# A change to a kernel

A Trainium2 kernel in raw Bass. Each change is traced through the code before it is run; then its result is given, and at the end why.

## The inputs

From the reference program:

~~~python
kernel_name = 'mk_hybrid_d1_jaxref_r8_ab92a6'
~~~

The reference program's inputs, by name, type and shape:

~~~text
L0_attn_a_x: float32 [8, 512, 128]
L0_attn_a_norm_w: float32 [128]
L0_attn_a_in_proj_W: float32 [128, 772]
L0_attn_a_conv_W: float32 [4, 512]
L0_attn_a_conv_b: float32 [512]
L0_attn_a_dt_bias: float32 [4]
L0_attn_a_A_log: float32 [4]
L0_attn_a_D: float32 [4]
L0_attn_a_gnorm_w: float32 [256]
L0_attn_a_zero_W: float32 [128, 256]
L0_attn_a_one_W: float32 [128, 256]
L0_attn_a_fusion_W: float32 [768, 128]
L0_attn_b_Wqkv_w: float32 [384, 128]
L0_attn_b_Wqkv_b: float32 [384]
L0_attn_b_out_w: float32 [128, 128]
L0_attn_b_out_b: float32 [128]
L0_attn_b_distance_decay: float32 [1]
L0_ffn_wqkv: float32 [2, 128, 1536]
L0_ffn_q_scale: float32 [2, 64]
L0_ffn_k_scale: float32 [2, 64]
L0_ffn_wo: float32 [2, 512, 128]
L0_ffn_ln_g: float32 [2, 128]
L0_ffn_ln_b: float32 [2, 128]
L0_ffn_w1: float32 [2, 128, 682]
L0_ffn_b1: float32 [2, 682]
L0_ffn_w2: float32 [2, 341, 128]
L0_ffn_b2: float32 [2, 128]
~~~

## The kernel

This version passes the check below. Parts that the changes do not touch are left out, as marked.

~~~python
import numpy as np
import concourse.bass as bass
from concourse import mybir
F32 = mybir.dt.float32
BF16 = mybir.dt.bfloat16
ALU = mybir.AluOpType
ACT = mybir.ActivationFunctionType
AX = mybir.AxisListType
P = 128
B, L = 8, 512
TPS = L // P
NT = B * TPS
# ... lines 13 to 97 left out
def hybrid_block(nc, a, out):
    from contextlib import ExitStack
    ctx = ExitStack()
    with ctx:
# ... lines 102 to 104 left out
        store = ctx.enter_context(nc.sbuf_tensor("store", [P, 52000], F32))
        mem = Arena(store)
        bank = [ctx.enter_context(nc.psum_tensor(f"bank{i}", [P, 512], F32)) for i in range(8)]
        X = mem.take(NT, P)
# ... lines 109 to 169 left out
        S = mem.take(4, TPS, L)
# ... lines 171 to 224 left out
        qk_done, v_done, sq_done = sem("qk_done"), sem("v_done"), sem("sq_done")
        ss_done, norm_done = sem("ss_done"), sem("norm_done")
        rot_done, add_done, roped_done = sem("rot_done"), sem("add_done"), sem("roped_done")
# ... lines 228 to 315 left out
            meet(act, 1)
            act.wait_ge(wT_done, 1)
            nc.scalar.activation(wqkvT[:, :, :].rearrange("p i n -> p (i n)"), bank[0][:, 0:3 * P], ACT.Copy)
            nc.scalar.activation(outT[:, :], bank[0][:, 3 * P:4 * P], ACT.Copy)
            act.wait_ge(dd_step, 2)
            dist = turned[:, :, :].rearrange("p i n -> p (i n)")[:, 0:2 * L - P]
            nc.scalar.activation(dist, dist, ACT.Exp, scale=straight[:, 1, 2:3]).then_inc(dd_step, 1)
            act.wait_ge(dd_step, 3)
            nc.scalar.activation(decay[:, :], dist, ACT.Copy, scale=float(1.0 / np.sqrt(np.float32(DA))))
            meet(act, 2)
        def start_dve(dve):
            meet(dve, 1)
            dve.wait_ge(prep_w, 16 * PREP_LOADS)
            nc.vector.tensor_scalar(straight[:, 1, 1:2], straight[:, 1, 0:1], -1.0, None, ALU.mult).then_inc(dd_step, 1)
            dve.wait_ge(dd_step, 1)
            nc.vector.tensor_tensor(straight[:, 1, 2:3], straight[:, 1, 0:1], straight[:, 1, 1:2], ALU.min).then_inc(dd_step, 1)
            meet(dve, 2)
        def end_sp(sp):
            sp.dma_start(out.rearrange("b (t p) d -> p (b t) d", p=P), X[:, :, :]).then_inc(stored, 16)
            sp.wait_ge(stored, 16)
            sp.wait_ge(attn_w, 16 * ATTN_LOADS * ATTN_ROUNDS)
            sp.wait_ge(ff_w, 16 * FF_LOADS * ATTN_ROUNDS)
        def load_attn(sp, l):
            sp.dma_start(wqkv, a["L0_ffn_wqkv"][bass.ds(l, 1), :, :].rearrange("o p n -> (o p) n")).then_inc(attn_w, 16)
            sp.dma_start(wo, a["L0_ffn_wo"][bass.ds(l, 1), :, :].rearrange("o (b p) n -> p (o b) n", p=P)).then_inc(attn_w, 16)
            for i, name in enumerate(("q_scale", "k_scale")):
                sp.dma_start(qk_scale[:, i, :], a[f"L0_ffn_{name}"][bass.ds(l, 1), :].to_broadcast([P, DH])).then_inc(attn_w, 16)
        def load_ff(sp, l):
            sp.dma_start(w1, a["L0_ffn_w1"][bass.ds(l, 1), :, :].rearrange("o p n -> (o p) n")).then_inc(ff_w, 16)
            sp.dma_start(w2[:, 0:2, :], a["L0_ffn_w2"][bass.ds(l, 1), 0:2 * P, :].rearrange("o (b p) n -> p (o b) n", p=P)).then_inc(ff_w, 16)
            n = HB[2][1]
            sp.dma_start(w2[0:n, 2, :], a["L0_ffn_w2"][bass.ds(l, 1), 2 * P:HID, :].rearrange("o p n -> (o p) n")).then_inc(ff_w, 16)
            sp.dma_start(w2[n:n + 1, 2, :], a["L0_ffn_b2"][bass.ds(l, 1), :]).then_inc(ff_w, 16)
            for i, name in enumerate(("ln_g", "ln_b")):
                sp.dma_start(ln_gb[:, i:i + 1], a[f"L0_ffn_{name}"][bass.ds(l, 1), :].rearrange("o p -> p o")).then_inc(ff_w, 16)
            for half in range(2):
                at = half * HID
                sp.dma_start(b1[:, half, 0:2], a["L0_ffn_b1"][bass.ds(l, 1), at:at + 2 * P].rearrange("o (b p) -> p (o b)", p=P)).then_inc(ff_w, 16)
                sp.dma_start(b1[0:n, half, 2:3], a["L0_ffn_b1"][bass.ds(l, 1), at + 2 * P:at + HID].rearrange("o p -> p o")).then_inc(ff_w, 16)
        def transformer_sp(sp, call, meets):
            def shift_values(q, j):
                n = 4 * q + j
                sp.wait_ge(v_ready, n + 2)
                sp.dma_start(VA[WIN:P, j, :], V[0:WIN, j, :]).then_inc(va_in[j], 16)
                if j < TPS - 1:
                    sp.wait_ge(o_done, n + SLOTS - 2)
                    sp.dma_start(VA[0:WIN, j + 1, :], V[WIN:P, j, :]).then_inc(va_in[j], 16)
            def stage_shifted(s, q, j):
                sp.wait_ge(xT_done, 4 * q + j + 1)
                y = Y[:, bass.ds(4 * s + j, 1), :].rearrange("p o d -> p (o d)")
                sp.dma_start(yq[:, j, 0:64], y[:, 0:64]).then_inc(y_in[j], 16)
                sp.dma_start(yq[1:P, j, 64:P], y[0:P - 1, 64:P]).then_inc(y_in[j], 16)
                if j:
                    y = Y[:, bass.ds(4 * s + j - 1, 1), :].rearrange("p o d -> p (o d)")
                    sp.dma_start(yq[0:1, j, 64:P], y[P - 1:P, 64:P]).then_inc(y_in[j], 16)
            with sp.Fori(0, DEPTH) as l:
                q0 = l * B + call * SEQS
                for j in range(TPS):
                    stage_shifted(0, q0, j)
                with sp.Fori(0, B - 1) as s:
                    for j in range(TPS):
                        stage_shifted(s + 1, q0 + s + 1, j)
                        shift_values(q0 + s, j)
                for j in range(TPS):
                    shift_values(q0 + (B - 1), j)
                meet(sp, l * 2 + meets + 1)
                hold(sp)
                load_attn(sp, 1 - l)
                meet(sp, l * 2 + meets + 2)
                hold(sp)
                load_ff(sp, 1 - l)
        def transformer_pe(pe, call, meets):
            def x_transpose(q, j, first):
                pe.wait_ge(y_in[j], (48 if j else 32) * (q + 1))
                if not first:
                    pe.wait_ge(v_ready, 4 * q + j)
                nc.tensor.transpose(bank[2][:, j * P:(j + 1) * P], yq[:, j, :], ident).then_inc(xT_done, 1)
            def project_qk(q, j, i):
                if i == 0:
                    pe.wait_ge(hT_ready, 4 * q + j + 1)
# ... lines 396 to 411 stand in the diff
                    for b in range(PAIRS):
                        last = nc.tensor.transpose(bank[5 + i][:, b * P:(b + 1) * P], roped[:, i, b * P:(b + 1) * P], ident)
                    last.then_inc(qkT_done, 1)
            def scores(q, j):
                n2 = 8 * q + 2 * j
                pe.wait_ge(qT_ready, n2 + 2)
                pe.wait_ge(exp_done, n2 + 2)
                hold(pe)
                for e in range(2):
                    rows = slice(e * DH, (e + 1) * DH)
                    for half in range(2):
                        first = 1 if j == 0 and half == 0 else 0
                        nc.tensor.matmul(bank[3 + e][half * WIN:(half + 1) * WIN, :], ident_b[rows, rows],
                                         band_b[rows, first, :, :].rearrange("p b w -> p (b w)"),
                                         start=True, stop=False, skip_group_check=True)
                for b in range(PAIRS):
                    for e in range(2):
                        rows = slice(e * DH, (e + 1) * DH)
                        for half in range(2):
                            last = nc.tensor.matmul(bank[3 + e][half * WIN:(half + 1) * WIN, b * P:(b + 1) * P],
                                                    qT[rows, b, half * WIN:(half + 1) * WIN],
                                                    kT[rows, b, j * P + half * WIN:(j + 1) * P + half * WIN],
                                                    start=False, stop=(b == PAIRS - 1), skip_group_check=True)
                        if b == PAIRS - 1:
                            last.then_inc(sim_done, 1)
            def prob_transpose(q, j, e, more):
                n2 = 8 * q + 2 * j
                pe.wait_ge(exp_done, n2 + e + 3)
                if more:
                    pe.wait_ge(qT_ready, n2 + e + 3)
                for b in range(PAIRS):
                    last = nc.tensor.transpose(bank[5 + e][:, b * P:(b + 1) * P], prob[:, e, b, :], ident)
                last.then_inc(pT_done, 1)
            def weigh_values(q, j):
                n2 = 8 * q + 2 * j
                pe.wait_ge(wo_added, 4 * q + j + 1)
                pe.wait_ge(va_in[j], (32 if j < TPS - 1 else 16) * (q + 1))
                for e in range(2):
                    pe.wait_ge(pT_ready, n2 + e + 1)
                    for b in range(PAIRS):
                        h = 2 * b + e
                        for half, v in ((0, VA), (1, V)):
                            last = nc.tensor.matmul(bank[7][half * WIN:(half + 1) * WIN, h * DH:(h + 1) * DH],
                                                    probT[:, e, b, half * WIN:(half + 1) * WIN], v[:, j, h * DH:(h + 1) * DH],
                                                    start=True, stop=True, skip_group_check=True)
                last.then_inc(o_done, 1)
            def o_transpose(q, j):
                pe.wait_ge(onorm_ready, 4 * q + j + 1)
                for b in range(PAIRS):
                    last = nc.tensor.transpose(bank[7][:, b * P:(b + 1) * P], onorm[:, b * P:(b + 1) * P], ident)
                last.then_inc(oT_done, 1)
            def project_out(q, j):
                pe.wait_ge(oT_ready, 4 * q + j + 1)
                for b in range(PAIRS):
                    last = nc.tensor.matmul(bank[7][:, 0:P], oT[:, b, :], wo[:, b, :],
                                            start=(b == 0), stop=(b == PAIRS - 1))
                last.then_inc(wo_done, 1)
            def attention_sequence(q, before, more):
                for j in range(TPS):
                    prev = (q, j - 1) if j else (q - 1, TPS - 1)
                    has_prev = before or j > 0
                    nxt = (q, j + 1) if j < 3 else (q + 1, 0)
                    ahead = (q, 3) if j == 0 else (q + 1, j - 1)
                    has_next, has_ahead = more or j < 3, more or j == 0
# ... lines 476 to 485 stand in the diff
                    if has_ahead:
                        project_qk(*ahead, 0)
                    if has_prev:
                        project_out(*prev)
# ... lines 490 to 497 stand in the diff
                    last = nc.tensor.transpose(bank[0][:, j * P:(j + 1) * P], yseq[:, j * P:(j + 1) * P], ident)
                last.then_inc(fxT_done, 1)
            def ff_back(q):
                pe.wait_ge(fT_ready, 2 * q + 2)
                for j in range(TPS):
                    last = nc.tensor.transpose(bank[1][:, j * P:(j + 1) * P], fT[:, j * P:(j + 1) * P], ident)
                last.then_inc(fback_done, 1)
            def ff_normed(q):
                pe.wait_ge(fn_ready, q + 1)
                for j in range(TPS):
                    last = nc.tensor.transpose(bank[2][:, j * P:(j + 1) * P], fn[:, j, :], ident)
                last.then_inc(fnT_done, 1)
            def ff_up(q, i, odd):
                at, n = HB[i]
                if i == 0:
                    pe.wait_ge(fnT_ready, q + 1)
                pe.wait_ge(hidden_ready, 3 * q + i + 1)
                for half in (1, 0):
                    to = bank[3 + 2 * ((odd + i) % 2) + half][0:n, :]
                    nc.tensor.matmul(to, w1[:, half * HID + at:half * HID + at + n], fnT[:, odd, :],
                                     start=True, stop=True).then_inc(up_done, 1)
            def ff_down(q):
                pe.wait_ge(down_added, q + 1)
                pe.wait_ge(hidden_ready, 3 * q + 5)
                for j in range(TPS):
                    for i in range(3):
                        last = nc.tensor.matmul(bank[7][:, j * P:(j + 1) * P], hidden[:, i, j * P:(j + 1) * P],
                                                w2[:, i, :], start=(i == 0), stop=(i == 2))
                last.then_inc(down_done, 1)
            def ff_round(q, odd, more):
                if more:
                    ff_norm_in(q + 1)
                ff_up(q, 0, odd)
                if more:
                    ff_back(q + 1)
                ff_up(q, 1, odd)
                ff_up(q, 2, odd)
                if more:
                    ff_normed(q + 1)
                ff_down(q)
            with pe.Fori(0, DEPTH) as l:
                q0 = l * B + call * SEQS
                pe.wait_ge(attn_w, (l + (call * DEPTH + 1)) * (16 * ATTN_LOADS))
# ... lines 541 to 550 stand in the diff
                attention_sequence(q0 + (B - 1), True, False)
                weigh_values(q0 + (B - 1), TPS - 1)
                o_transpose(q0 + (B - 1), TPS - 1)
                project_out(q0 + (B - 1), TPS - 1)
                meet(pe, l * 2 + meets + 1)
                pe.wait_ge(ff_w, (l + (call * DEPTH + 1)) * (16 * FF_LOADS))
                ff_norm_in(q0)
                ff_back(q0)
                ff_normed(q0)
                with pe.Fori(0, B - 2, 2) as s:
                    ff_round(q0 + s, 0, True)
                    ff_round(q0 + s + 1, 1, True)
                ff_round(q0 + (B - 2), 0, True)
                ff_round(q0 + (B - 1), 1, False)
                meet(pe, l * 2 + meets + 2)
        def transformer_act(act, call, meets):
            def squares(q, j):
                n = 4 * q + j
                for i in range(2):
                    act.wait_ge(qk_done, 2 * n + i + 1)
                    if i == 0:
                        act.wait_ge(ss_done, n + 1)
                    nc.scalar.activation(sq[:, i, :], bank[i][:, :], ACT.Square).then_inc(sq_done, 1)
            def copy_v(q, j):
                n = 4 * q + j
                act.wait_ge(v_done, n + 1)
                act.wait_ge(o_done, n + 1)
                nc.scalar.activation(V[:, j, :], bank[2][:, :], ACT.Copy).then_inc(v_ready, 1)
            def copy_qkT(q, j):
                n2 = 8 * q + 2 * j
                act.wait_ge(qkT_done, n2 + 3)
                nc.scalar.activation(qT[:, :, :].rearrange("p b t -> p (b t)"), bank[5][:, :], ACT.Copy).then_inc(qT_ready, 1)
                act.wait_ge(qkT_done, n2 + 4)
                nc.scalar.activation(kT[:, :, WIN + j * P:WIN + (j + 1) * P], bank[6][:, :].rearrange("p (b t) -> p b t", b=PAIRS),
                                     ACT.Copy).then_inc(qT_ready, 1)
            def exps(q, j, e):
                n2 = 8 * q + 2 * j
                act.wait_ge(max_done, n2 + e + 1)
                act.wait_ge(pT_done, n2 + e + 1)
                for b in range(PAIRS):
                    h = 2 * b + e
                    last = nc.scalar.activation(prob[:, e, b, :], bank[3 + e][:, b * P:(b + 1) * P], ACT.Exp,
                                                bias=nmax[:, e, b:b + 1], accum_out=psums[:, h:h + 1])
                last.then_inc(exp_done, 1)
            def copy_pT(q, j, e):
                act.wait_ge(pT_done, 8 * q + 2 * j + e + 3)
                nc.scalar.activation(probT[:, e, :, :].rearrange("p b t -> p (b t)"), bank[5 + e][:, :],
                                     ACT.Copy).then_inc(pT_ready, 1)
            def copy_oT(q, j):
                act.wait_ge(oT_done, 4 * q + j + 1)
                nc.scalar.activation(oT[:, :, :].rearrange("p b t -> p (b t)"), bank[7][:, :], ACT.Copy).then_inc(oT_ready, 1)
            def attention_sequence(q, before, more):
                for j in range(TPS):
# ... lines 604 to 611 stand in the diff
                        copy_oT(*((q, j - 1) if j else (q - 1, TPS - 1)))
                    exps(q, j, 1)
                    copy_pT(q, j, 0)
                    copy_pT(q, j, 1)
            def ff_gates(q, odd):
                for i, (at, n) in enumerate(HB):
                    act.wait_ge(up_done, 6 * q + 2 * i + 1)
                    nc.scalar.activation(gate[0:n, i, :], bank[4 + 2 * ((odd + i) % 2)][0:n, :], ACT.Gelu,
                                         bias=b1[0:n, 1, i:i + 1]).then_inc(gate_ready, 1)
            with act.Fori(0, DEPTH) as l:
                q0 = l * B + call * SEQS
                for j in range(2):
                    squares(q0, j)
                    copy_v(q0, j)
                copy_qkT(q0, 0)
                attention_sequence(q0, False, True)
                with act.Fori(1, B - 1) as s:
                    attention_sequence(q0 + s, True, True)
                attention_sequence(q0 + (B - 1), True, False)
                copy_oT(q0 + (B - 1), TPS - 1)
                meet(act, l * 2 + meets + 1)
                act.wait_ge(ff_w, (l + (call * DEPTH + 1)) * (16 * FF_LOADS))
                with act.Fori(0, B, 2) as s:
                    ff_gates(q0 + s, 0)
                    ff_gates(q0 + s + 1, 1)
                meet(act, l * 2 + meets + 2)
        def layernorm_dve(dve, k):
            for t in range(NT):
                nc.vector.bn_stats(stat_all[:, t, :], X[:, t, :]).then_inc(stat_done, 1)
            dve.wait_ge(stat_done, NT * (k + 1))
            for t in range(NT):
                nc.vector.bn_aggr(mv_all[:, t, :], stat_all[:, t, :]).then_inc(mv_done, 1)
            dve.wait_ge(mv_done, NT * (k + 1))
            nc.vector.tensor_tensor(Y[:, :, :], X[:, :, :], bc(mv_all[:, :, 0], 2, P), ALU.subtract).then_inc(centred, 1)
            dve.wait_ge(centred, k + 1)
            dve.wait_ge(rstd_done, k + 1)
            nc.vector.tensor_tensor(Y[:, :, :], Y[:, :, :], bc(rstd_all, 2, P), ALU.mult)
        def layernorm_pool(pool, k):
            pool.wait_ge(mv_done, NT * (k + 1))
            nc.gpsimd.tensor_scalar(rstd_all[:, :], mv_all[:, :, 1], EPS, None, ALU.add).then_inc(eps_done, 1)
            pool.wait_ge(eps_done, k + 1)
            nc.gpsimd.tensor_tensor(rstd_all[:, :], rstd_all[:, :], minus_half[:, 0:NT], ALU.pow).then_inc(rstd_done, 1)
        def add_branch_dve(dve):
            nc.vector.tensor_tensor(X[:, :, :], X[:, :, :], Y[:, :, :], ALU.add).then_inc(branch_added, 1)
        def transformer_dve(dve, call, meets):
            def take_x(q, j, first):
                dve.wait_ge(xT_done, 4 * q + (TPS if first else j + 1) + TPS)
                nc.vector.tensor_copy(hT[:, j * P:(j + 1) * P], bank[2][:, j * P:(j + 1) * P]).then_inc(hT_ready, 1)
            def rotate(q, j, i):
                n2, at = 8 * q + 2 * j, 2 * (j % 2) + i
                dve.wait_ge(sq_done, n2 + i + 1)
                dve.wait_ge(roped_done, n2 + i + 1)
                nc.vector.tensor_tensor(straight[:, at, :].rearrange("p (h d) -> p h d", d=DH),
                                        bank[i][:, :].rearrange("p (h d) -> p h d", d=DH),
                                        bc(rope[:, j, i, 0, :], 1, H), ALU.mult)
                src = bank[i][:, :].rearrange("p (h u d) -> p h u d", u=2, d=DH // 2)[:, :, ::-1, :]
                dst = turned[:, at, :].rearrange("p (h u d) -> p h u d", u=2, d=DH // 2)
                nc.vector.tensor_tensor(dst, src, bc(rope[:, j, i, 1, :].rearrange("p (u d) -> p u d", u=2), 1, H),
                                        ALU.mult).then_inc(rot_done, 1)
            def square_sums(q, j):
                n = 4 * q + j
                flat = norm[:, 2 * (j % 2):2 * (j % 2) + 2, :].rearrange("p i h -> p (i h)")
                dve.wait_ge(roped_done, 2 * n + 2)
                nc.vector.tensor_reduce(flat, sq[:, :, :].rearrange("p i (h d) -> p (i h) d", d=DH), AX.X, ALU.add).then_inc(ss_done, 1)
                dve.wait_ge(ss_done, n + 2)
                nc.vector.tensor_scalar(flat, flat, 1e-24, None, ALU.max).then_inc(clip_done, 1)
            def maxima(q, j, e):
                dve.wait_ge(sim_done, 8 * q + 2 * j + e + 1)
                nc.vector.tensor_reduce(nmax[:, e, :], bank[3 + e][:, :].rearrange("p (b w) -> p b w", w=P),
                                        AX.X, ALU.max, negate=True).then_inc(max_done, 1)
            def inverse_sums(q, j):
                dve.wait_ge(exp_done, 8 * q + 2 * j + 4)
                nc.vector.reciprocal(pinv[:, :], psums[:, :]).then_inc(pinv_done, 1)
            def take_o(q, j):
                n = 4 * q + j
                dve.wait_ge(o_done, n + SLOTS + 1)
                dve.wait_ge(pinv_done, n + 1)
                nc.vector.tensor_tensor(onorm[:, :].rearrange("p (h d) -> p h d", d=DH),
                                        bank[7][:, :].rearrange("p (h d) -> p h d", d=DH), bc(pinv[:, :], 2, DH),
                                        ALU.mult).then_inc(onorm_ready, 1)
            def add_out(s, q, j):
                dve.wait_ge(wo_done, 4 * q + j + 1)
                y = Y[:, bass.ds(4 * s + j, 1), :].rearrange("p o d -> p (o d)")
                nc.vector.tensor_tensor(y, bank[7][:, 0:P], y, ALU.add).then_inc(wo_added, 1)
            def attention_sequence(s, q, before, more):
# ... lines 697 to 702 stand in the diff
                        take_o(*prev)
# ... lines 704 to 714 stand in the diff
            def ff_shift(q):
                dve.wait_ge(fxT_done, q + 1)
                nc.vector.tensor_copy(fT[0:64, 0:L], bank[0][0:64, :]).then_inc(fT_ready, 1)
                nc.vector.tensor_copy(fT[64:P, 1:L + 1], bank[0][64:P, :]).then_inc(fT_ready, 1)
            def ff_stats(q):
                dve.wait_ge(fback_done, q + 1)
                for j in range(TPS):
                    nc.vector.bn_stats(fstat[:, j, :], bank[1][:, j * P:(j + 1) * P]).then_inc(fstat_done, 1)
                dve.wait_ge(fstat_done, TPS * (q + 1))
                hold(dve)
                for j in range(TPS):
                    last = nc.vector.bn_aggr(fmv[:, j, :], fstat[:, j, :])
                    last.then_inc(fvar_done, 1)
            def ff_normalize(q):
                dve.wait_ge(frstd_done, q + 1)
                for j in range(TPS):
                    last = nc.vector.tensor_scalar(fn[:, j, :], bank[1][:, j * P:(j + 1) * P], fmv[:, j, 0:1],
                                                   frstd[:, j:j + 1], ALU.subtract, ALU.mult)
                last.then_inc(fn_ready, 1)
            def ff_affine(q, odd):
                dve.wait_ge(fnT_done, q + 1)
                nc.vector.tensor_scalar(fnT[:, odd, :], bank[2][:, :], ln_gb[:, 0:1], ln_gb[:, 1:2],
                                        ALU.mult, ALU.add).then_inc(fnT_ready, 1)
            def ff_product(q, i, odd):
                at, n = HB[i]
                dve.wait_ge(gate_ready, 3 * q + i + 1)
                dve.wait_ge(up_done, 6 * q + 2 * i + 2)
                nc.vector.scalar_tensor_tensor(out=hidden[0:n, i, :], in0=bank[3 + 2 * ((odd + i) % 2)][0:n, :],
                                               scalar=b1[0:n, 0, i:i + 1], in1=gate[0:n, i, :],
                                               op0=ALU.add, op1=ALU.mult).then_inc(hidden_ready, 1)
            def ff_add(s, q):
                dve.wait_ge(down_done, q + 1)
                y = Y[:, bass.ds(4 * s, TPS), :].rearrange("p o d -> p (o d)")
                nc.vector.tensor_tensor(y, bank[7][:, :], y, ALU.add).then_inc(down_added, 1)
            def ff_round(s, q, odd, more):
                if more:
                    ff_shift(q + 1)
                ff_product(q, 0, odd)
                if more:
                    ff_stats(q + 1)
                ff_product(q, 1, odd)
                if more:
                    ff_normalize(q + 1)
                ff_product(q, 2, odd)
                if more:
                    ff_affine(q + 1, 1 - odd)
                ff_add(s, q)
            with dve.Fori(0, DEPTH) as l:
                q0 = l * B + call * SEQS
                for j in range(TPS):
                    take_x(q0, j, True)
                dve.wait_ge(tab_ready, 6 * (l + (call * DEPTH + 1)))
                for j in range(2):
                    rotate(q0, j, 0)
                    rotate(q0, j, 1)
                    square_sums(q0, j)
                attention_sequence(0, q0, False, True)
                with dve.Fori(1, B - 1) as s:
                    attention_sequence(s, q0 + s, True, True)
                attention_sequence(B - 1, q0 + (B - 1), True, False)
                take_o(q0 + (B - 1), TPS - 1)
                add_out(B - 1, q0 + (B - 1), TPS - 1)
                meet(dve, l * 2 + meets + 1)
                dve.wait_ge(ff_w, (l + (call * DEPTH + 1)) * (16 * FF_LOADS))
                ff_shift(q0)
                ff_stats(q0)
                ff_normalize(q0)
                ff_affine(q0, 0)
                with dve.Fori(0, B - 2, 2) as s:
                    ff_round(s, q0 + s, 0, True)
                    ff_round(s + 1, q0 + s + 1, 1, True)
                ff_round(B - 2, q0 + (B - 2), 0, True)
                ff_round(B - 1, q0 + (B - 1), 1, False)
                meet(dve, l * 2 + meets + 2)
        def transformer_pool(pool, call, meets):
            def add_turned(q, j, i):
                at = 2 * (j % 2) + i
                pool.wait_ge(rot_done, 8 * q + 2 * j + i + 3)
                nc.gpsimd.tensor_tensor(straight[:, at, :], straight[:, at, :], turned[:, at, :], ALU.add).then_inc(add_done, 1)
            def inverse_norms(q, j):
                flat = norm[:, 2 * (j % 2):2 * (j % 2) + 2, :].rearrange("p i h -> p (i h)")
                pool.wait_ge(clip_done, 4 * q + j + 1)
                hold(pool)
                nc.gpsimd.tensor_tensor(flat, flat, minus_half[:, 0:2 * H], ALU.pow).then_inc(norm_done, 1)
            def normalize(q, j, i):
                n2, at = 8 * q + 2 * j, 2 * (j % 2) + i
                if i == 0:
                    pool.wait_ge(norm_done, 4 * q + j + 1)
                pool.wait_ge(add_done, n2 + i + 1)
                pool.wait_ge(qkT_done, n2 + i + 1)
                nc.gpsimd.tensor_tensor(roped[:, i, :].rearrange("p (h d) -> p h d", d=DH),
                                        straight[:, at, :].rearrange("p (h d) -> p h d", d=DH),
# ... lines 807 to 815 stand in the diff
                    if more or j < 2:
                        finish_qk(*((q, j + 2) if j < 2 else (q + 1, j - 2)))
            def rope_tables():
                half = DH // 2
                for i in range(2):
                    nc.gpsimd.tensor_tensor(rope[:, :, i, 0, :], rope_base[:, :, i, 0, :], bc(qk_scale[:, i, :], 1, TPS),
                                            ALU.mult).then_inc(tab_ready, 1)
                    for u in range(2):
                        at, frm = slice(u * half, (u + 1) * half), slice((1 - u) * half, (2 - u) * half)
                        nc.gpsimd.tensor_tensor(rope[:, :, i, 1, at], rope_base[:, :, i, 1, at], bc(qk_scale[:, i, frm], 1, TPS),
                                                ALU.mult).then_inc(tab_ready, 1)
            def ff_stage(s, q):
                hold(pool)
                nc.gpsimd.tensor_copy(yseq[:, :], Y[:, bass.ds(4 * s, TPS), :].rearrange("p o d -> p (o d)")).then_inc(f_staged, 1)
            def ff_rstd(q):
                pool.wait_ge(fvar_done, TPS * (q + 1))
                hold(pool)
                nc.gpsimd.tensor_scalar(frstd[:, :], fmv[:, :, 1], EPS, None, ALU.add).then_inc(feps_done, 1)
                pool.wait_ge(feps_done, q + 1)
                nc.gpsimd.tensor_tensor(frstd[:, :], frstd[:, :], minus_half[:, 0:TPS], ALU.pow).then_inc(frstd_done, 1)
            with pool.Fori(0, DEPTH) as l:
                q0 = l * B + call * SEQS
                pool.wait_ge(attn_w, (l + (call * DEPTH + 1)) * (16 * ATTN_LOADS))
                rope_tables()
                finish_qk(q0, 0)
                finish_qk(q0, 1)
                with pool.Fori(0, B - 1) as s:
                    attention_sequence(s, q0 + s, True)
                attention_sequence(B - 1, q0 + (B - 1), False)
                meet(pool, l * 2 + meets + 1)
                ff_stage(0, q0)
                pool.wait_ge(fxT_done, q0 + 1)
                ff_stage(1, q0 + 1)
                ff_rstd(q0)
                with pool.Fori(0, B - 2) as s:
                    ff_rstd(q0 + s + 1)
                    pool.wait_ge(fxT_done, q0 + s + 2)
                    ff_stage(s + 2, q0 + s + 2)
                ff_rstd(q0 + (B - 1))
                meet(pool, l * 2 + meets + 2)
        def transformer_zeros(pool):
            nc.gpsimd.memset(kT[:, :, 0:WIN], 0.0)
            nc.gpsimd.memset(VA[0:WIN, 0, :], 0.0)
            nc.gpsimd.memset(yq[0:1, 0, 64:P], 0.0)
            nc.gpsimd.memset(fT[:, 0:1], 0.0)
        def decayed_sp(sp):
            def combine(q, half):
                heads = slice(half * HA // 2, (half + 1) * HA // 2)
                for t, to in ((0, QC), (1, KC)):
                    for x in range(PARTS):
                        for y in range(PARTS):
                            row = (x * PARTS + y) * DA
                            part = x if t == 0 else y
                            src = parts_dram[t, part].rearrange("(h d) n -> d h n", d=DA)[:, heads, :]
                            sp.dma_start(to[row:row + DA, heads, :], src).then_inc(combos_in[half], 16)
            def send(q):
                for t in range(2):
                    sp.wait_ge(apart_ready, 2 * q + t + 1)
                    sp.dma_start(parts_dram[t].rearrange("a p n -> p a n"), apart[:, t, :, :]).then_inc(parts_out, 16)
                sp.wait_ge(parts_out, 32 * (q + 1))
            send(0)
            combine(0, 0)
            combine(0, 1)
            with sp.Fori(0, B - 1) as q:
                for half in range(2):
                    sp.wait_ge(combos_in[half], (q + 1) * (16 * COMBOS))
                send(q + 1)
                sp.wait_ge(score_done, 64 * q + 32)
                combine(q + 1, 0)
                sp.wait_ge(score_done, 64 * q + 64)
                combine(q + 1, 1)
        def decayed_pe(pe):
            def x_transpose(q):
                pe.wait_ge(a_staged, q + 1)
                for j in range(TPS):
                    last = nc.tensor.transpose(bank[7][:, j * P:(j + 1) * P], aseq[:, j * P:(j + 1) * P], ident)
                last.then_inc(axT_done, 1)
            def project(q, t):
                if t == 0:
                    pe.wait_ge(axT_ready, q + 1)
                else:
                    pe.wait_ge(afull_ready, 2 * q + 1)
                nc.tensor.matmul(bank[7][:, :], wqkvT[:, t, :], axT[:, :], start=True, stop=True).then_inc(aqk_done, 1)
            def project_v(q):
                pe.wait_ge(afull_ready, 2 * q + 2)
                for j in range(TPS):
                    last = nc.tensor.matmul(bank[7][:, j * P:(j + 1) * P], axT[:, j * P:(j + 1) * P], wqkvT[:, 2, :],
                                            start=True, stop=True)
                last.then_inc(av_done, 1)
# ... lines 905 to 947 left out
            def sequence(q, before, more):
                k = LEAD
                for u in range(HA * TPS):
# ... lines 951 to 957 left out
                    if h % 4 == 0:
                        if h:
                            weigh(q, h // 4 - 1, c)
                        elif before:
# ... lines 962 to 965 left out
                    if h == 1:
                        if before:
                            untranspose(q - 1, 3)
                        project_v(q)
                    elif h % 4 == 1:
                        untranspose(q, h // 4 - 1)
                    if before and h == 2:
                        out_transpose(q - 1)
                    if before and h == 3:
                        out_project(q - 1)
                    if more and h == 4:
                        if before:
# ... lines 978 to 980 left out
                        x_transpose(q + 1)
                    if more and h in (5, 6):
                        project(q + 1, h - 5)
            x_transpose(0)
            project(0, 0)
            project(0, 1)
# ... lines 987 to 997 left out
        def decayed_act(act):
# ... lines 999 to 1005 left out
            def exps(q, h):
                for c in range(TPS):
                    act.wait_ge(at_done, 64 * q + 4 * h + c + 17)
                    if h % 4 == 0:
                        act.wait_ge(av_out, 16 * q + h + c + 1)
                    nc.scalar.activation(AT[:, h % 4, c, :], bank[2 + c][:, :], ACT.Exp, scale=-1.0).then_inc(aexp_done, 1)
# ... lines 1012 to 1017 left out
            def sequence(q, before, more):
                for h in range(HA):
                    exps(q, h)
                    if h == 0 and before:
# ... lines 1022 to 1024 left out
                    if h == 2 and before:
# ... lines 1026 to 1041 left out
        def decayed_dve(dve):
# ... lines 1043 to 1066 left out
            def sequence(q, before, more):
                for h in range(HA):
                    for t in range(TPS):
                        scale_scores(q, h, t)
                    if h == 3:
                        if before:
# ... lines 1073 to 1076 left out
                    if h == 5 and before:
# ... lines 1078 to 1181 left out
        def mamba_pe(pe):
            def x_transpose(r):
                pe.wait_ge(m_staged, r + 1)
                for j in range(TPS):
                    last = nc.tensor.transpose(bank[1][:, j * P:(j + 1) * P], mseq[:, j, :], ident)
                last.then_inc(mxT_done, 1)
            def project(r, odd, b, to):
                if b == 0:
                    pe.wait_ge(xnT_ready, r + 1)
                nc.tensor.matmul(to[:, :], w_in[:, DI + b * P:DI + (b + 1) * P], xnT[:, odd, :],
                                 start=True, stop=True).then_inc(blk_done, 1)
# ... lines 1193 to 1203 left out
            def produce(q, odd, j, more, more2):
                r, b = (q + 1, j + 1) if j < 3 else (q + 2, 0)
                has_z, has_linear = (more if j < 3 else more2), more
                if has_z:
                    pe.wait_ge(conv_step, 12 * r + 3 * b)
                    project(r, 1 - odd if j < 3 else odd, b, bank[0])
# ... lines 1210 to 1263 left out
            def sequence(q, odd, before, more, more2):
                for j in range(TPS):
                    one, two = back(q, odd, j, 1), back(q, odd, j, 2)
                    tile_a(q, odd, j)
                    if j == 3 and more2:
                        pe.wait_ge(z_copied, 4 * q + 8)
                        x_transpose(q + 2)
                    tile_seg(q, j)
                    if before or j:
                        tile_b(*one)
                    if before or j > 1:
                        tile_c(two[0], two[2])
                    produce(q, odd, j, more, more2)
                    if before or j > 1:
                        tile_d(two[0], two[2])
            x_transpose(0)
            for b, i in enumerate((0, 2, 3, 4)):
                project(0, 0, b, bank[i])
# ... lines 1282 to 1287 left out
            x_transpose(1)
# ... lines 1289 to 1301 left out
        def mamba_act(act):
# ... lines 1303 to 1340 left out
            def sequence(q, odd, before, more, more2):
                nc.scalar.preload_act_table_set("natural_log_exp_and_others")
                for j in range(TPS):
# ... lines 1344 to 1347 left out
                    if before or j > 1:
# ... lines 1349 to 1354 left out
                    if before or j > 1:
# ... lines 1356 to 1377 left out
        def mamba_dve(dve):
# ... lines 1379 to 1442 left out
            def sequence(q, odd, before, more, more2):
                for j in range(TPS):
# ... lines 1445 to 1449 left out
                    if before or j > 1:
# ... lines 1451 to 1453 left out
                    if before or j:
# ... lines 1455 to 1458 left out
                    if before or j > 1:
# ... lines 1460 to 1485 left out
        def mamba_pool(pool):
# ... lines 1487 to 1539 left out
            def sequence(q, odd, before, more, more2):
                for j in range(TPS):
# ... lines 1542 to 1544 left out
                    if before or j > 1:
# ... lines 1546 to 1553 left out
                    if before or j:
# ... lines 1555 to 1677 left out
~~~

## The check

Each version is built for the chip and then run in the instruction-level simulator with its race detector on. The run must end, and the outputs must be finite and agree with the reference within bounds. A version can fail by a data race, a semaphore race, a deadlock, NaN or inf, wrong values, a read of memory that it has not written, or a refusal by the build. The simulator fills memory that was never written with NaN and refuses most reads of bytes that still belong to an earlier tile. The race detector takes semaphore waits and drains, with what follows from them, as order. Queue order serves between TensorE's matmuls and transposes, except in the row-tile case below; on another engine it does not order a compute instruction's write after an earlier compute instruction's read, whatever the distance. It also counts as data races, when nothing orders them, two engines on one PSUM bank and 32-partition quadrant, reads included; two matmuls from different row tiles of one tiling mode into one bank and quadrant; and two Pool instructions in which different Q7 cores both read or both write the same 16 partitions, the cores being counted from each operand's start partition. A wait on an engine's compute instruction covers its earlier compute instructions. Most reads of SBUF or PSUM bytes last written under another tensor's name are refused, padding included.

## Change 1, to the kernel above

~~~diff
--- before.py
+++ after.py
@@ -396,16 +396,12 @@
                 pe.wait_ge(rot_done, 8 * q + 2 * j + i + 1)
                 nc.tensor.matmul(bank[i][:, :], hT[:, j * P:(j + 1) * P], wqkv[:, i * INNER:(i + 1) * INNER],
                                  start=True, stop=True).then_inc(qk_done, 1)
-            def project_v(q, j, x_ahead=True):
+            def project_v(q, j, x_behind):
                 pe.wait_ge(v_ready, 4 * q + j + 1)
-                if x_ahead:
+                if x_behind:
                     pe.wait_ge(hT_ready, 4 * q + j + 2)
                 nc.tensor.matmul(bank[2][:, :], hT[:, j * P:(j + 1) * P], wqkv[:, 2 * INNER:3 * INNER],
                                  start=True, stop=True).then_inc(v_done, 1)
-            def project(q, j):
-                project_qk(q, j, 0)
-                project_qk(q, j, 1)
-                project_v(q, j)
             def qk_transpose(q, j):
                 for i in range(2):
                     pe.wait_ge(roped_done, 8 * q + 2 * j + i + 5)
@@ -476,10 +472,10 @@
                     scores(q, j)
                     if has_prev:
                         weigh_values(*prev)
+                    if more or j < 2:
+                        project_v(*((q, j + 2) if j < 2 else (q + 1, j - 2)), more or j == 0)
                     if has_next:
                         qk_transpose(*nxt)
-                    if more:
-                        x_transpose(q + 1, j, False)
                     if has_prev:
                         o_transpose(*prev)
                     prob_transpose(q, j, 0, has_next)
@@ -490,8 +486,8 @@
                     if has_ahead:
                         project_qk(*ahead, 1)
                     prob_transpose(q, j, 1, has_next)
-                    if has_ahead:
-                        project_v(*ahead, more)
+                    if more:
+                        x_transpose(q + 1, j, False)
             def ff_norm_in(q):
                 pe.wait_ge(f_staged, q + 1)
                 for j in range(TPS):
@@ -541,10 +537,13 @@
                 for j in range(TPS):
                     x_transpose(q0, j, True)
                 pe.wait_ge(hT_ready, 4 * q0 + TPS)
-                project(q0, 0)
-                project(q0, 1)
+                for j in range(2):
+                    for i in range(2):
+                        project_qk(q0, j, i)
+                    project_v(q0, j, False)
                 qk_transpose(q0, 0)
-                project(q0, 2)
+                for i in range(2):
+                    project_qk(q0, 2, i)
                 attention_sequence(q0, False, True)
                 with pe.Fori(1, B - 1) as s:
                     attention_sequence(q0 + s, True, True)
@@ -604,8 +603,9 @@
                     if more or j < 2:
                         ahead = (q, j + 2) if j < 2 else (q + 1, j - 2)
                         squares(*ahead)
+                    exps(q, j, 0)
+                    if more or j < 2:
                         copy_v(*ahead)
-                    exps(q, j, 0)
                     if more or j < 3:
                         copy_qkT(*((q, j + 1) if j < 3 else (q + 1, 0)))
                     if before or j:
@@ -697,6 +697,10 @@
                 for j in range(TPS):
                     has_prev = before or j > 0
                     prev = (q, j - 1) if j else (q - 1, TPS - 1)
+                    if j and more:
+                        take_x(q + 1, j - 1, False)
+                    if j == 0 and before:
+                        take_x(q, TPS - 1, False)
                     maxima(q, j, 0)
                     maxima(q, j, 1)
                     if has_prev:
@@ -704,11 +708,8 @@
                     if more or j < 2:
                         ahead = (q, j + 2) if j < 2 else (q + 1, j - 2)
                         rotate(*ahead, 0)
+                        square_sums(*ahead)
                         rotate(*ahead, 1)
-                    if more:
-                        take_x(q + 1, j, False)
-                    if more or j < 2:
-                        square_sums(*ahead)
                     inverse_sums(q, j)
                     if has_prev:
                         add_out(s if j else s - 1, *prev)
@@ -807,9 +808,9 @@
                                         bc(norm[:, at, :], 2, DH), ALU.mult).then_inc(roped_done, 1)
             def finish_qk(q, j):
                 add_turned(q, j, 0)
-                add_turned(q, j, 1)
                 inverse_norms(q, j)
                 normalize(q, j, 0)
+                add_turned(q, j, 1)
                 normalize(q, j, 1)
             def attention_sequence(s, q, more):
                 for j in range(TPS):
~~~

### Trace

1. The hunks in order.
- H1: `project_v` takes `x_behind`, which guards `hT_ready >= 4q+j+2`; `project` is removed. Touches `bank[2]`, `hT`, `v_ready`.
- H2: PE `project_v` moves to just after `weigh_values`, now for tile (q, j+2), flag `more or j == 0`; `x_transpose` leaves that place.
- H3: `x_transpose(q+1, j)` moves to the end of the step.
- H4: the PE prologue calls `project_v(q0, 0..1, False)`; tile 2 gets only `project_qk`.
- H5: ACT runs `exps(q, j, 0)` before `copy_v(*ahead)`.
- H6, H7: DVE `take_x` moves to the start of the following step; `square_sums` moves between the two `rotate` calls.
- H8: Pool `add_turned(q, j, 1)` moves after `normalize(q, j, 0)`.

2. Numbering. Let n = 4q+j for tile and step. Initial semaphore values are in lines left out; the offsets are inferred from the passing waits. `copy_v(n)` leaves `v_ready` at n+2 (`shift_values` waits `n + 2`). `take_x(m)` leaves `hT_ready` at m+1 and waits `xT_done >= m+5`, so `x_transpose(m)` leaves m+5. `rotate` waits `roped_done >= n2+i+1` and `qk_transpose` waits `+5`, so `normalize(n, i)` leaves 2n+i+5; `add_turned` waits `rot_done >= 2n+i+3`, the value left by `rotate(n, i)`.

3. New PE order at step n: scores(n), weigh(n-1), project_v(n+2), qk_transpose(n+1), o_transpose(n-1), prob_transpose(n,0), project_qk(n+3,0), project_out(n-1), project_qk(n+3,1), prob_transpose(n,1), x_transpose(n+4). Counts per sequence: `project_v` runs for tiles 0, 1 in the prologue, then 2 to 31; `take_x` for tiles 4 to 31, tile 31 at j=0 of the last sequence. Totals match the old ones.

4. `bank[2]`, PE write against ACT read. project_v(n+2) waits `v_ready >= n+3`, that is copy_v(n+1) finished. x_transpose(n+4) waits `v_ready >= 4*q+j` with tile n+4, value n+4, that is copy_v(n+2) finished. Both writes follow the previous ACT read.

5. `bank[2]`, PE write against DVE read. x_transpose(n+3) ends step n-1; take_x(n+3) starts DVE step n. project_v(n+2) waits `hT_ready >= (n+2)+2 = n+4`, which is take_x(n+3). At n=0 the value 4 is met by the prologue; at n=1, 5 is take_x(4). In the last sequence j=0 (n=28) waits 32, take_x(31), flag true; j=1 has flag false, tile 32 does not exist, and the earlier wait already covers take_x(31). copy_v(n+2) follows `v_done`, hence take_x(n+3); take_x(n+4) follows x_transpose(n+4), hence copy_v(n+2). ACT and DVE never share the bank.

6. `hT` overwrite: take_x(n+4) writes column block j, last read by project_v(n) at PE step n-2 and project_qk(n) earlier. It waits on x_transpose(n+4), a later PE instruction, and a wait covers the earlier ones. project_qk(n+3,0) at step n waits `hT_ready >= n+4`, take_x(n+3), first in DVE step n, whose transpose ended PE step n-1. No cycle there.

7. ACT step n: squares(n+2), exps(n,0), copy_v(n+2), copy_qkT(n+1), copy_oT(n-1), exps(n,1), copy_pT(n,0), copy_pT(n,1). On SP, stage_shifted(n+4) precedes shift_values(n) and waits `xT_done >= n+5`, x_transpose(n), four steps back; shift_values(n-1) needs copy_v(n-1), so the queue drains.

8. `square_sums(m)` before `rotate(m, 1)`. It reads all of `sq`: `tensor_reduce(flat, sq[:, :, :]...)`, both i. Its only wait is `dve.wait_ge(roped_done, 2 * n + 2)`. In the old order `rotate(m, 1)` came first, with `dve.wait_ge(sq_done, n2 + i + 1)` = 2m+2, the ACT write of `sq[:, 1, :]`. Now only `rotate(m, 0)` precedes it, waiting `sq_done >= 2m+1`, the write of `sq[:, 0, :]`. Does another earlier wait cover the write of `sq[:, 1, :]` for m = n+2?

9. The waits ahead of it in DVE step n.
- take_x(n+3): x_transpose(n+3), PE step n-1, before squares(n+2) can be known finished.
- maxima(n, e): scores(n), which waited on copy_qkT(n) and exps(n-1,1), both in ACT step n-1, before squares(n+2).
- take_o(n-1): `dve.wait_ge(o_done, n + SLOTS + 1)` is met by weigh(n-1), which waits `pT_ready` from copy_pT(n-1), the end of ACT step n-1. PE's first wait on anything after squares(n+2) is qk-side or `exp_done` in prob_transpose(n,0), later than weigh(n-1). project_v(n+2) waits only copy_v(n+1).
- `roped_done >= 2m+2` is normalize(m-2, 1) (2(m-2)+6), in Pool step n-2; `rotate(m,0)` waits 2m+1, older still.
First trip n=0, m=2: DVE holds `sq_done >= 5`; the write of `sq[:, 1, :]` raises it to 6. Middle n=13, m=15: 31 against 32. Last n=29, m=31: 63 against 64. The read of `sq[:, 1, :]` is unordered with ACT's Square write on every step. The printed `squares` shows two separate activations, each with its own increment, so the first does not cover the second.

10. The other direction. squares(m+1, 0) waits `ss_done >= n+1` on the reduce, unchanged, so the overwrite of `sq` stays ordered. The prologue keeps rotate, rotate, square_sums, so `sq[:, 1, :]` is written before any loop read; no unwritten memory is met, and a stale read would give finite values.

11. `norm` overwrite by square_sums(m): the slot was last read by normalize(m-2, 1), covered by its own `roped_done` wait. `rotate(m, 1)` still waits on `sq_done >= 2m+2` before reading `bank[1]`, so ACT and DVE stay apart on that bank.

12. H8. Pool order: add_turned(0) needs rotate(m,0); inverse_norms needs `clip_done` from square_sums(m); normalize(0) needs `qkT_done >= 2m+1`, an earlier tile's transpose; add_turned(1) needs rotate(m,1), which waits only on normalize(m-2,1). `add_done` still counts i=0 then i=1, matching `n2 + i + 1`, and normalize(1) waits on it. In the prologue, DVE issues both rotates without needing this tile's Pool work. No cycle.

13. Weighing. Bank 2 sharing, counts and queue cycles close in steps 3 to 7 and 12. Step 9 leaves one unordered pair, DVE's reduce over `sq[:, 1, :]` against ACT's `Square` write, first met at n=0 for tile 2 and independent of timing, since no wait chain links them. The forecast is a data race on `sq`, reported before any wrong values.

Verdict before the run: it fails with a data race (chance of passing: 4 in 100).

### Result

The version failed with a data race.

~~~text
RaceCondition: Single-core race (core 0)
READ(store) without proper synchronization with prior op WRITE(store) which is Activation instruction #281, but this READ is only synchronized with Activation instructions through #280.
Prior Instruction I-7426 : ACT Activation wait:S[qk_done]>=R[Activation_tmp_7423] out=[dt.float32@store_set+17384:[[52000, 128], [1, 512]]] in=[dt.float32@bank1_set:[[512, 128], [1, 512]], 0, 1, 0] func=ActivationFunctionType.Square  update:S[sq_done]++1
Current Instruction I-10345 : DVE TensorReduce wait:S[roped_done]>=R[DVE_tmp_10342] out=[dt.float32@store_set+24040:[[52000, 128], [1, 16]]] in=[dt.float32@store_set+16872:[[52000, 128], [64, 16], [1, 64]]] op=AluOpType.add axis=AxisListType.X  update:S[ss_done]++1
~~~

## Trying a fix

Step 9 of the trace already found this fault. Activation #281 is `squares`' write of `sq[:, 1, :]`; the DVE TensorReduce is `square_sums`, reading from offset 16872 and ordered only through #280. The repair must supply `sq_done >= 2 * n + 2` before the reduce, keeping its new place.

~~~diff
--- before.py
+++ after.py
@@ -672,4 +672,5 @@
                 n = 4 * q + j
                 flat = norm[:, 2 * (j % 2):2 * (j % 2) + 2, :].rearrange("p i h -> p (i h)")
+                dve.wait_ge(sq_done, 2 * n + 2)
                 dve.wait_ge(roped_done, 2 * n + 2)
                 nc.vector.tensor_reduce(flat, sq[:, :, :].rearrange("p i (h d) -> p (i h) d", d=DH), AX.X, ALU.add).then_inc(ss_done, 1)
~~~

The count 2n+2 is reached by the second Square, so both halves of `sq` are ordered before the reduce. That Square needs `project_qk` of its tile, which waits only on the previous tile's `rotate`, so no cycle appears. Were `squares` of the next tile to precede the wait in `rotate(m, 1)`, its increment would still follow the counted ones. A second fault hidden behind the first, in the bank 2 or Pool reordering, is the remaining risk. Chance of passing: 88 in 100.

The patched version passed the check.

The run confirms that the added `sq_done` wait closes the race and that the version ends with values in bounds; it was not run on a chip. It cures the fault and keeps every move, and gives up only a reduce that starts before the second `Square`. The prologue needed no mending. The forecast says that `project_qk` "waits only on the previous tile's `rotate`"; for i = 0 it also waits `hT_ready`. No hunk was tested alone.

## Why change 1 failed

By the check, a read of another engine's output needs order after that very write, from a wait or a drain, directly or through a chain. In the passing kernel `rotate(*ahead, 1)` ran before the reduce and its `dve.wait_ge(sq_done, n2 + i + 1)` protected it. A chip is exposed too (not run): the Trainium skill, "Trainium Architecture — The Big Picture", says engines run in parallel, ordered only by semaphores, so the reduce could sum old squares and give finite, wrong norms.

The trace in hindsight. Steps 8 and 9 decided it.

Step 12 is false where it says that rotate(m,1) "waits only on normalize(m-2,1)": it also waits on `sq_done >= 2m+2`, as step 11 states. Step 9 is false where it says that project_v(n+2) "waits only copy_v(n+1)": it also waits on take_x(n+3), as step 5 states. Neither changes the finding: take_x(n+3) waits on x_transpose(n+3) in PE step n-1, and nothing before that transpose waits for `squares(n+2)`. The patched version also runs to the end. Step 3 is false where it calls its counts "per sequence": tiles 0 to 31 are the tiles of one trip of the `DEPTH` loop, which covers eight sequences. Step 8's "only wait" holds for the reduce; `square_sums` also waits on `ss_done`, after the reduce and before its clip.

Step 2's offsets were inferred from the passing waits, because the initial values are in left-out lines, and step 9's `o_done` claim depends on the unprinted `SLOTS`. The patched version keeps every hunk and passes the simulator, which agrees with the findings of steps 3 to 7, 11 and 12 on `bank[2]`, counts and cycles. The message does not name the trip; tile 2 is likely.

To carry over. When an instruction is moved ahead of a neighbour on the same engine, list the waits it inherited from that neighbour. Check that each write by another engine that it reads or overwrites, and each read by another engine that it overwrites, is still ordered before it, by a wait or drain or by what follows from them, for every part of the buffer.
